# A change to a kernel

A Trainium2 kernel in raw Bass. Each change is traced through the code before it is run; then its result is given, and at the end why.

## The inputs

From the reference program:

~~~python
kernel_name = 'mk_adj_resnorm_d1_adj_r2_7bb461'
_drawn_inputs = setup_inputs
def setup_inputs(seed: int=0):
    np.random.seed(seed)
    _w = jnp.asarray
    def _rec_inputs():
        import jax
        import jax.numpy as jnp
        _gk = jax.random.key(seed)
        x = 7.22e-05 + 1 * jax.random.normal(jax.random.fold_in(_gk, 1), (16, 512, 512), jnp.float32)
        _w = (1.0 + jnp.arange(512, dtype=jnp.float32)) ** (-0.5)
        _w = _w / _w.mean()
        _pij = jnp.clip(0.0078125 * _w[:, None] * _w[None, :], 0.0, 1.0)
        _a = jax.random.uniform(jax.random.fold_in(_gk, 2), (512, 512)) < _pij
        _a = jnp.logical_or(_a, jnp.eye(512, dtype=bool))
        _af = _a.astype(jnp.float32)
        adj = _af
        return (x, adj)
    x, adj = _rec_inputs()
    def _L0_gnn_setup():
        import jax, jax.numpy as jnp
        import numpy as np
        EPS = 1e-08
        def _row_stochastic_causal(A, causal_mask):
            A = A * causal_mask
            deg = jnp.maximum(A.sum(axis=-1, keepdims=True), EPS)
            return A / deg
        key = jax.random.key(seed)
        k = jax.random.split(key, 5)
        B, N, D = (4, 1024, 512)
        s = 1.0 / np.sqrt(D)
        h = jax.random.normal(k[0], (B, N, D), dtype=jnp.float32)
        W_lang = jax.random.normal(k[1], (D, D), dtype=jnp.float32) * s
        W_grav = jax.random.normal(k[2], (D, D), dtype=jnp.float32) * s
        W_V = jax.random.normal(k[3], (D, D), dtype=jnp.float32) * s
        W_O = jax.random.normal(k[4], (D, D), dtype=jnp.float32) * s
        causal_mask = jnp.tril(jnp.ones((N, N), dtype=jnp.float32))
        gate_logit = jnp.zeros((), jnp.float32)
        log_sigma = jnp.zeros((), jnp.float32)
        return {'h': h, 'causal_mask': causal_mask, 'W_lang': W_lang, 'W_grav': W_grav, 'W_V': W_V, 'W_O': W_O, 'gate_logit': gate_logit, 'log_sigma': log_sigma}
    _L0_gnn_all = _L0_gnn_setup()
    _L0_gnn_in = {k: v for k, v in _L0_gnn_all.items() if k in ('W_lang', 'W_grav', 'W_V', 'W_O', 'gate_logit', 'log_sigma')}
    del _L0_gnn_all
    return {'x': x, 'adj': adj, 'L0_gnn_W_lang': _L0_gnn_in['W_lang'], 'L0_gnn_W_grav': _L0_gnn_in['W_grav'], 'L0_gnn_W_V': _L0_gnn_in['W_V'], 'L0_gnn_W_O': _L0_gnn_in['W_O'], 'L0_gnn_gate_logit': _L0_gnn_in['gate_logit'], 'L0_gnn_log_sigma': _L0_gnn_in['log_sigma']}
def setup_inputs(seed=0):
    import zlib
    import numpy as np
    out = dict(_drawn_inputs(seed))
    spreads = {}
    factors = {}
    for name, (base, spread) in spreads.items():
        noise = np.random.default_rng([zlib.crc32(name.encode()), seed]).standard_normal(out[name].shape)
        drawn = base * np.exp(spread * noise) if base else spread * noise
        out[name] = jnp.asarray(drawn.astype(out[name].dtype))
    for name, factor in factors.items():
        out[name] = (out[name] * factor).astype(out[name].dtype)
    return out
~~~

## The kernel

This version passes the check below. Parts that the changes do not touch are left out, as marked.

~~~python
from contextlib import ExitStack
import concourse.bass as bass
from concourse import mybir
ALU = mybir.AluOpType
ACT = mybir.ActivationFunctionType
F32 = mybir.dt.float32
F32R = mybir.dt.float32r
P = 128
EPS_DEG = 1e-8
EPS_NORM = 1e-8
EPS_LN = 1e-5
RING = 4
Q = 32
WARM_UP = 10
G_BLOCKS = [(0, 1, 2), (1, 2, 3), (2, 3), (0, 3)]
OFF_BLOCKS = [(i, j) for i in range(4) for j in G_BLOCKS[i] if j != i]
START = [(kind, k) for k in range(4) for kind in ("xT", "wgT")] + [("wlT", k) for k in range(4)]
PROLOGUE = ([("zg", k) for k in range(4)] + [("zl", k) for k in range(3)] + [("wvo", k) for k in range(4)]
            + [("zl", 3)] + [("u", k) for k in range(4)])
BATCH = ([("zg", 1, 0), ("hsq", 0, 0), ("zg", 1, 1), ("zg", 1, 2), ("zg", 1, 3), ("zl", 1, 0), ("r", 0, 0),
          ("zl", 1, 1), ("zl", 1, 2), ("zl", 1, 3), ("u", 1, 0), ("u", 1, 1), ("u", 1, 2), ("u", 1, 3)]
         + [("out", 0, i) for i in range(4)])
LAST = (BATCH[:10]
        + [("u", 1, 0), ("kT", 0, 0), ("kT", 0, 1), ("out", 0, 0), ("hsq", 1, 0), ("kT", 0, 2), ("kT", 0, 3),
           ("out", 0, 1), ("out", 0, 2), ("r", 1, 0), ("u", 1, 1), ("u", 1, 2), ("u", 1, 3), ("kT", 1, 0),
           ("out", 0, 3), ("kT", 1, 1), ("out", 1, 0), ("kT", 1, 2), ("out", 1, 1), ("kT", 1, 3), ("out", 1, 2),
           ("out", 1, 3)])
SPLIT = ("zg", "zl", "u", "kT")
def splits(tiles):
    return [t for t in tiles if t[0] in SPLIT]
class Stream:
# ... lines 32 to 35 left out
    def number(self, name):
        return self.tiles + self.place[name]
    def upto(self, name):
        return self.tiles + (self.place[name] + 1)
    def split_upto(self, name):
        return self.split + (self.place_split[name] + 1)
    def bank(self, name):
        return (self.first + self.place[name]) % RING
def graph_attention(nc, x, adj, w_lang, w_grav, w_v, w_o, gate_logit, log_sigma, out):
    B, N, D = x.shape
    T = N // P
    QN = P // Q
    assert N == D == 4 * P and B >= 4 and B % 2 == 0
    n_pro = len(PROLOGUE)
# ... lines 50 to 56 left out
    with ExitStack() as ctx:
        def sb(name, shape, dt=F32):
            return ctx.enter_context(nc.sbuf_tensor(name, shape, dt))
        def sem(name):
            return ctx.enter_context(nc.semaphore(name))
# ... lines 62 to 64 left out
        xT, zg, zl, kT = hi_lo("xT"), hi_lo("zg"), hi_lo("zl"), hi_lo("kT")
# ... lines 66 to 77 left out
        hsq = sb("hsq", [P, T])
        nsq = sb("nsq", [P, T])
# ... lines 80 to 100 left out
        g_bank = [ctx.enter_context(nc.psum_tensor(f"g_bank{i}", [P, N], F32)) for i in range(T)]
        ring = [ctx.enter_context(nc.psum_tensor(f"ring{i}", [P, N], F32)) for i in range(RING)]
# ... lines 103 to 110 left out
        neg_half_ready, scalar_exps, scalar_step = sem("neg_half_ready"), sem("scalar_exps"), sem("scalar_step")
        wv_hi, wv_split = sem("wv_hi"), sem("wv_split")
        table_loaded = sem("table_loaded")
        whole_transposed, whole_hi, whole_split = sem("whole_transposed"), sem("whole_hi"), sem("whole_split")
        stream_ready, hi_written, evacuated = sem("stream_ready"), sem("hi_written"), sem("evacuated")
        gg_rows, gg_diag, gg_off, gg_full = sem("gg_rows"), sem("gg_diag"), sem("gg_off"), sem("gg_full")
        gl_rows, gl_diag, gl_off, gl_full = sem("gl_rows"), sem("gl_diag"), sem("gl_off"), sem("gl_full")
        r_clamped, r_ready, mask_r_ready = sem("r_clamped"), sem("r_ready"), sem("mask_r_ready")
        first_mask_r_ready = sem("first_mask_r_ready")
        hsq_widened, r_widened = sem("hsq_widened"), sem("r_widened")
        exp_arg, exp_done, ag_masked, ag_scaled = sem("exp_arg"), sem("exp_done"), sem("ag_masked"), sem("ag_scaled")
        al_masked, k_ready = sem("al_masked"), sem("k_ready")
        deg_step = sem("deg_step")
        DEG_G, DEG_ALL = 3, 7
# ... lines 125 to 131 left out
        k_turned = nc.dram_tensor("k_turned", [T, P, N], F32).ap()
# ... lines 133 to 135 left out
        off_turned = nc.dram_tensor("off_turned", [2, P, len(OFF_BLOCKS) * P], F32).ap()
        off_by_part = off_turned.rearrange("g (b j) (d r) -> g d j b r", j=Q, d=QN)
        off_wide = off[:, :, :].rearrange("p s n -> p (s n)")
        block = ctx.enter_context(nc.Block())
        def all_batches(engine, batch, last_two):
            per, per_split = len(BATCH), len(splits(BATCH))
            with engine.Fori(0, (B - 2) // 2) as pair:
                for parity in range(2):
                    b = pair * 2 + parity
                    batch(b, parity, Stream(BATCH, b * per + n_pro, b * per_split + n_pro, parity * per % RING))
            b = B - 2
            last_two(b, Stream(LAST, b * per + n_pro, b * per_split + n_pro, 0))
        @block.sync
        def _(sp):
            def load_blocks(tile, blocks, loaded):
                for a in range(QN):
                    sp.dma_start(tile[a * Q:(a + 1) * Q, :, :].rearrange("j k (c i) -> j k c i", i=Q),
                                 blocks[a]).then_inc(loaded, 16)
            def store_rows(b, rows=y):
                for i in range(T):
                    sp.wait_ge(y_done, b * T + (i + 1))
                    sp.dma_start(out_rows[b][i], rows[:, i, :]).then_inc(stored, 16)
            def load_residual(b):
                sp.wait_ge(stored, b * (16 * T))
                sp.dma_start(y[:, :, :], x_rows[b]).then_inc(y_loaded, 16)
            for k in range(T):
                sp.dma_start(y[:, :, k * P:(k + 1) * P], x_rows[0][:, :, k * P:(k + 1) * P])\
                    .then_inc(x0_loaded[k], 16)
            sp.dma_start(wl_nat[:, :, :], natural(w_lang)).then_inc(wl_loaded, 16)
            sp.dma_start(wv_nat[:, :, :], natural(w_v)).then_inc(wv_loaded, 16)
            load_blocks(wo_blocks, w_o_blocks, wo_loaded)
            sp.dma_start(gate_in, gate_logit.to_broadcast([P, 1])).then_inc(scalars_loaded, 16)
            sp.dma_start(sig_in, log_sigma.to_broadcast([P, 1])).then_inc(scalars_loaded, 16)
            sp.dma_start(mask[:, :, :], natural(adj)).then_inc(adj_loaded, 16)
            sp.wait_ge(wv_split, T)
            load_blocks(xb, x_blocks[1], xb_loaded)
            def turn_off(which, b, rows_done):
                g = ("g", "l").index(which)
                sp.wait_ge(rows_done, b * T + T)
                sp.dma_start(off_turned[g], off_wide).then_inc(off_stored, 16)
                sp.wait_ge(off_stored, b * 32 + (g + 1) * 16)
                for d in range(QN):
                    sp.dma_start(off_wide[d * Q:(d + 1) * Q, :].rearrange("j (b r) -> j b r", b=QN),
                                 off_by_part[g, d]).then_inc(off_loaded, 16)
            def turn_k(b):
                for i in range(T):
                    sp.wait_ge(k_blocks, b * T + (i + 1))
                    sp.dma_start(k_turned[i], ag[:, i, :]).then_inc(k_stored[i], 16)
                    if i:
                        fetch_k(b, i - 1)
                fetch_k(b, T - 1)
            def fetch_k(b, i):
                sp.wait_ge(k_stored[i], b * 16 + 16)
                for d in range(QN):
                    sp.dma_start(al[d * Q:(d + 1) * Q, i, :].rearrange("j (b r) -> j b r", b=QN),
                                 k_by_part[i, d]).then_inc(k_loaded[i], 16)
            def load_x(b):
                sp.wait_ge(whole_transposed, b * T)
                load_blocks(xb, x_blocks[b], xb_loaded)
            def turns(b, residual=True):
                turn_off("g", b, gg_off)
                if residual:
                    load_residual(b)
                turn_off("l", b, gl_off)
                turn_k(b)
            def batch(b):
                load_x(b + 3)
                store_rows(b)
                turns(b + 1)
            def last_two(b, stream):
                sp.wait_ge(whole_transposed, b * T + 2 * T)
                sp.dma_start(y_last[:, :, :], x_rows[b + 1]).then_inc(y_last_loaded, 16)
                store_rows(b)
                store_rows(b + 1, y_last)
            load_x(2)
            turns(0, residual=False)
            with sp.Fori(0, B - 3) as step:
                batch(step)
            store_rows(B - 3)
            load_residual(B - 2)
            last_two(B - 2, None)
            sp.wait_ge(stored, 16 * T * B)
        @block.tensor
        def _(pe):
            def claim_bank(n):
                if not isinstance(n, int) or n >= RING:
                    pe.wait_ge(evacuated, n - (RING - 1))
            def transposed(bank, blocks):
                for j, blk in enumerate(blocks):
# ... lines 225 to 231 left out
            def product(psum, left, right):
                for k in range(T):
                    last = product_step(psum, left, right, k)
                return last
            def column_block(pair, i):
                return lambda k: tuple(t[:, k, i * P:(i + 1) * P] for t in pair)
            def whole_row(pair):
                return lambda k: tuple(t[:, k, :] for t in pair)
            def project(bank, kind, i):
                if kind == "zg":
                    last = product(bank[:, :], column_block(wgT, i), whole_row(xT))
                elif kind == "zl":
                    last = product(bank[:, :], column_block(wlT, i), whole_row(xT))
                else:
                    last = product(bank[:, :], column_block(xT, i), whole_row(wvo))
                last.then_inc(stream_ready, 1)
# ... lines 248 to 305 left out
            class Steps:
# ... lines 307 to 311 left out
                def gram_g(self, db, row_tiles=range(T)):
                    for i in row_tiles:
                        gram_row(zg, i, gg_rows)
                def gram_l(self, db):
                    for i in range(T):
                        pe.wait_ge(exp_arg, (self.b + db) * T + (i + 1))
                        gram_row(zl, i, gl_rows)
# ... lines 319 to 322 left out
                def hsq_as_rows(self, db):
                    pe.wait_ge(hsq_widened, (self.b + db) + 1)
                    self.column_as_rows("hsq", db, hsq_wide)
# ... lines 326 to 328 left out
                def r_as_rows(self, db):
                    pe.wait_ge(r_widened, (self.b + db) + 1)
                    self.column_as_rows("r", db, r_wide)
                def column_as_rows(self, kind, db, wide):
                    bank = self.begin((kind, db, 0))
                    nc.tensor.transpose(bank[:, 0:P], wide[:, :, :].rearrange("p s t -> p (s t)"), ident[:, :])\
                        .then_inc(stream_ready, 1)
                def project(self, kind, i):
                    bank = self.begin((kind, 1, i))
                    if (kind, i) == ("zg", 0):
                        pe.wait_ge(whole_split, self.b * T + 2 * T)
                    project(bank, kind, i)
                def transpose_k(self, db, i):
                    bank = self.begin(("kT", db, i))
                    pe.wait_ge(k_ready, (self.b + db) * T + (i + 1))
                    transposed(bank, [al[:, i, j * P:(j + 1) * P] for j in range(T)]).then_inc(stream_ready, 1)
                def aggregate(self, db, i, parity, by_dma=False):
                    bank = self.begin(("out", db, i))
                    if by_dma:
                        pe.wait_ge(kT_split, self.b * T + (i + 1))
                    else:
                        pe.wait_ge(evacuated, self.stream.upto(("kT", db, i)))
                    kT_i = [t[:, i, :].rearrange("p (k n) -> p k n", n=P) for t in kT]
                    product(bank[:, :], lambda k: tuple(t[:, k, :] for t in kT_i), whole_row(u[parity]))\
                        .then_inc(stream_ready, 1)
            def batch(b, parity, stream):
                s = Steps(b, stream)
                s.gram_g(0)
                s.project("zg", 0)
                s.hsq_as_rows(0)
                for i in range(1, T):
                    s.project("zg", i)
                s.gram_l(0)
                s.project("zl", 0)
                s.r_as_rows(0)
                for i in range(1, T):
                    s.project("zl", i)
                for i in range(T):
                    s.project("u", i)
                for i in range(T):
                    s.aggregate(0, i, parity, by_dma=True)
            def last_two(b, stream):
                s = Steps(b, stream)
                s.gram_g(0)
                s.project("zg", 0)
                s.mirror_g(0)
                for i in range(1, T):
                    s.project("zg", i)
                s.gram_l(0)
                s.project("zl", 0)
                s.mirror_l(0)
                s.r_as_rows(0)
                for i in range(1, T):
                    s.project("zl", i)
                s.project("u", 0)
                pe.wait_ge(evacuated, stream.upto(("zg", 1, T - 1)))
                pe.wait_ge(al_masked, b * T + T)
                s.gram_g(1, range(T - 1))
                s.transpose_k(0, 0)
                s.gram_g(1, [T - 1])
                s.transpose_k(0, 1)
                s.aggregate(0, 0, 0)
                s.mirror_g(1)
                s.transpose_k(0, 2)
                s.transpose_k(0, 3)
                s.aggregate(0, 1, 0)
                s.gram_l(1)
                s.aggregate(0, 2, 0)
                s.r_as_rows(1)
                s.mirror_l(1)
                s.project("u", 1)
                s.project("u", 2)
                s.project("u", 3)
                s.transpose_k(1, 0)
                s.aggregate(0, 3, 0)
                s.transpose_k(1, 1)
                pe.wait_ge(evacuated, stream.upto(("u", 1, T - 1)))
                for i in range(T):
                    s.aggregate(1, i, 1)
                    if i + 2 < T:
                        s.transpose_k(1, i + 2)
            all_batches(pe, batch, last_two)
        @block.scalar
        def _(act):
# ... lines 413 to 442 left out
            class Steps:
                def __init__(self, b, stream):
                    self.b, self.stream = b, stream
                def hi(self, kind, db, i, pair):
                    name = (kind, db, i)
                    split_hi(ring[self.stream.bank(name)], self.stream.upto(name), pair, i)
                def hi_k(self, i):
                    act.wait_ge(k_loaded[i], self.b * (16 * QN) + 16 * QN)
                    nc.scalar.activation(kT[0][:, i, :].rearrange("p (k b i) -> p k b i", k=T, i=Q),
                                         al[:, i, :].rearrange("p (b k i) -> p k b i", k=T, i=Q), ACT.Copy)\
                        .then_inc(kT_hi_written, 1)
                def copy_off(self, db, diag_read, done, row_tiles=range(T)):
                    for i in row_tiles:
                        mine = [s for s, (a, _) in enumerate(OFF_BLOCKS) if a == i]
                        j0 = OFF_BLOCKS[mine[0]][1]
                        act.wait_ge(diag_read, (self.b + db) * T + (i + 1))
                        nc.scalar.activation(off[:, mine[0]:mine[-1] + 1, :],
                                             g_bank[i][:, j0 * P:(j0 + len(mine)) * P]
                                             .rearrange("p (c n) -> p c n", n=P), ACT.Copy).then_inc(done, 1)
                def copy_mirrors(self, which, done):
                    act.wait_ge(off_loaded, self.b * (32 * QN) + (16 * QN) * (("g", "l").index(which) + 1))
                    mirrored = off_wide.rearrange("p (b s i) -> p s b i", b=QN, i=Q)
                    for j in (1, 2, 3, 0):
                        mine = [s for s, (_, c) in enumerate(OFF_BLOCKS) if c == j]
                        i0 = OFF_BLOCKS[mine[0]][0]
                        last = nc.scalar.activation(
                            g_bank[j][:, i0 * P:(i0 + len(mine)) * P].rearrange("p (s b i) -> p s b i", b=QN, i=Q),
                            mirrored[:, mine[0]:mine[-1] + 1, :, :], ACT.Copy)
                    last.then_inc(done, 1)
                def widen(self, db, ready, count, col, wide, done):
                    act.wait_ge(ready, count)
                    nc.scalar.activation(wide[:, :, :], col[:, :].unsqueeze(1).to_broadcast([P, P // T, T]),
                                         ACT.Copy).then_inc(done, 1)
                def widen_hsq(self, db):
                    self.widen(db, gg_diag, (self.b + db) * T + T, hsq, hsq_wide, hsq_widened)
                def widen_r(self, db):
                    self.widen(db, r_ready, (self.b + db) + 1, r, r_wide, r_widened)
                def exp(self, db, i):
                    act.wait_ge(exp_arg, (self.b + db) * T + (i + 1))
                    nc.scalar.activation(ag[:, i, :], ag[:, i, :], ACT.Exp, scale=inv_sigma2).then_inc(exp_done, 1)
                def scale_ag(self, db):
                    act.wait_ge(deg_step, (self.b + db) * DEG_ALL + DEG_G)
                    for i in range(T):
                        nc.scalar.activation(ag[:, i, :], ag[:, i, :], ACT.Copy, scale=scale_g[:, i:i + 1])\
                            .then_inc(ag_scaled, 1)
            def until_zl(s, by_dma=False):
                if not by_dma:
                    s.copy_off(0, gg_diag, gg_off)
                s.widen_hsq(0)
                s.hi("zg", 1, 0, zg)
                if by_dma:
                    s.copy_mirrors("g", gg_full)
                s.hi("zg", 1, 1, zg)
                s.exp(0, 0)
                s.exp(0, 1)
                s.exp(0, 2)
                s.hi("zg", 1, 2, zg)
                s.exp(0, 3)
                s.hi("zg", 1, 3, zg)
                if not by_dma:
                    s.copy_off(0, gl_diag, gl_off)
                s.widen_r(0)
                s.hi("zl", 1, 0, zl)
                if by_dma:
                    s.copy_mirrors("l", gl_full)
                s.hi("zl", 1, 1, zl)
                s.scale_ag(0)
                s.hi("zl", 1, 2, zl)
                s.hi("zl", 1, 3, zl)
            def batch(b, parity, stream):
                s = Steps(b, stream)
                until_zl(s, by_dma=True)
                for i in range(3):
                    s.hi("u", 1, i, u[1 - parity])
                s.hi_k(0)
                s.hi("u", 1, 3, u[1 - parity])
                s.hi_k(1)
                for k in range(T):
                    whole_hi_part(b + 2, k, xT)
                    if k + 2 < T:
                        s.hi_k(k + 2)
            def last_two(b, stream):
                s = Steps(b, stream)
                until_zl(s)
                s.hi("u", 1, 0, u[1])
                s.copy_off(1, gg_diag, gg_off, range(T - 1))
                s.hi("kT", 0, 0, kT)
                s.copy_off(1, gg_diag, gg_off, [T - 1])
                s.widen_hsq(1)
                s.hi("kT", 0, 1, kT)
                s.hi("kT", 0, 2, kT)
                s.hi("kT", 0, 3, kT)
                for i in range(T):
                    s.exp(1, i)
                s.copy_off(1, gl_diag, gl_off)
                s.widen_r(1)
                s.scale_ag(1)
                s.hi("u", 1, 1, u[1])
                s.hi("u", 1, 2, u[1])
                s.hi("u", 1, 3, u[1])
                s.hi("kT", 1, 0, kT)
                for i in range(1, T):
                    s.hi("kT", 1, i, kT)
            all_batches(act, batch, last_two)
        @block.vector
        def _(dve):
# ... lines 549 to 562 left out
            def x_transpose(b, k):
                if k == 0:
                    dve.wait_ge(xb_loaded, b * (16 * QN))
                whole_transpose(b, k, xb)
# ... lines 567 to 601 left out
            class Steps:
                def __init__(self, b, stream):
                    self.b, self.stream = b, stream
                def rows(self, db, i):
                    return (self.b + db) * T + (i + 1)
                def lo(self, kind, db, i, pair):
                    name = (kind, db, i)
                    split_lo(ring[self.stream.bank(name)], self.stream.split_upto(name), pair, i)
                def diagonals(self, db, rows_done, factor, col, done, row_tiles=range(T), turned=None):
                    for i in row_tiles:
                        dve.wait_ge(rows_done, self.rows(db, i))
                        nc.vector.scalar_tensor_tensor(
                            out=diag_out[:, i, :], in0=g_bank[i][:, i * P:(i + 1) * P], scalar=factor,
                            in1=ident[:, :], op0=ALU.mult, op1=ALU.mult, accum_out=col[:, i:i + 1])\
                            .then_inc(done, 1)
                        if turned is not None:
                            mine = [s for s, (a, _) in enumerate(OFF_BLOCKS) if a == i]
                            j0 = OFF_BLOCKS[mine[0]][1]
                            nc.vector.transpose(
                                off_wide.rearrange("p (d s i) -> p s d i", d=QN, i=Q)[:, mine[0]:mine[-1] + 1],
                                g_bank[i][:, j0 * P:(j0 + len(mine)) * P]).then_inc(turned, 1)
                def repeat_row(self, kind, db):
                    bank = ring[self.stream.bank((kind, db, 0))]
                    dve.wait_ge(stream_ready, self.stream.upto((kind, db, 0)))
                    nc.vector.memset(wait_carrier[:, ("hsq", "r").index(kind)], 0.0)
                    for t in range(T):
                        last = nc.vector.stream_shuffle(row[:, t * P:(t + 1) * P], bank[:, 0:P], [t] * Q)
                    last.then_inc(evacuated, 1)
                def exponent(self, db, i):
                    nc.vector.scalar_tensor_tensor(
                        out=ag[:, i, :], in0=g_bank[i][:, :], scalar=hsq[:, i:i + 1], in1=row[:, :],
                        op0=ALU.subtract, op1=ALU.subtract).then_inc(exp_arg, 1)
                def exponents_row(self, db):
                    self.repeat_row("hsq", db)
                    self.exponents_full(db)
                def exponents_full(self, db):
                    dve.wait_ge(gg_full, (self.b + db) + 1)
                    dve.wait_ge(evacuated, self.stream.upto(("hsq", db, 0)))
                def mask_ag(self, db, i):
                    dve.wait_ge(exp_done, self.rows(db, i))
                    nc.vector.scalar_tensor_tensor(
                        out=ag[:, i, :], in0=ag[:, i, :], scalar=1.0, in1=mask[:, i, :],
                        op0=ALU.min, op1=ALU.mult, accum_out=sum_g[:, i:i + 1]).then_inc(ag_masked, 1)
                def scale_of_ag(self, db):
                    dve.wait_ge(ag_masked, self.rows(db, T - 1))
                    step = (self.b + db) * DEG_ALL
                    nc.vector.tensor_scalar_max(deg[:, 0, :], sum_g[:, :], EPS_DEG).then_inc(deg_step, 1)
                    dve.wait_ge(deg_step, step + 1)
                    nc.vector.reciprocal(deg[:, 1, :], deg[:, 0, :]).then_inc(deg_step, 1)
                    dve.wait_ge(deg_step, step + 2)
                    nc.vector.tensor_scalar_mul(scale_g[:, :], deg[:, 1, :], w_g).then_inc(deg_step, 1)
                def clamp_norms(self, db):
                    dve.wait_ge(gl_diag, self.rows(db, T - 1))
                    nc.vector.tensor_scalar_max(nsq_max[:, :], nsq[:, :], EPS_NORM * EPS_NORM)\
                        .then_inc(r_clamped, 1)
                def scale_first_mask(self, db):
                    dve.wait_ge(evacuated, self.stream.upto(("r", db, 0)))
                    nc.vector.tensor_tensor(mask_r[:, 0, :], mask[:, 0, :], row[:, :], ALU.mult)\
                        .then_inc(first_mask_r_ready, 1)
                def mask_al(self, db, i):
                    if i == 0:
                        dve.wait_ge(gl_full, (self.b + db) + 1)
                    if db == 0:
                        dve.wait_ge(mask_r_ready, self.rows(0, i))
                    elif i == 0:
                        dve.wait_ge(first_mask_r_ready, 1)
                    else:
                        dve.wait_ge(mask_r_ready, (self.b + db) * T + i)
                    nc.vector.scalar_tensor_tensor(
                        out=al[:, i, :], in0=g_bank[i][:, :], scalar=0.0, in1=mask_r[:, i, :],
                        op0=ALU.max, op1=ALU.mult, accum_out=sum_l[:, i:i + 1]).then_inc(al_masked, 1)
                def scale_of_al(self, db, first=0, end=T, earlier=0):
                    dve.wait_ge(al_masked, self.rows(db, end - 1))
                    step = (self.b + db) * DEG_ALL + (earlier * (DEG_ALL - DEG_G))
                    c = slice(first, end)
                    nc.vector.tensor_tensor(deg[:, 2, c], sum_l[:, c], r[:, c], ALU.mult).then_inc(deg_step, 1)
                    dve.wait_ge(deg_step, step + 4)
                    nc.vector.tensor_scalar_max(deg[:, 3, c], deg[:, 2, c], EPS_DEG).then_inc(deg_step, 1)
                    dve.wait_ge(deg_step, step + 5)
                    nc.vector.reciprocal(deg[:, 4, c], deg[:, 3, c]).then_inc(deg_step, 1)
                    dve.wait_ge(deg_step, step + 6)
                    nc.vector.scalar_tensor_tensor(out=scale_l[:, c], in0=deg[:, 4, c], scalar=w_l, in1=r[:, c],
                                                   op0=ALU.mult, op1=ALU.mult).then_inc(deg_step, 1)
                    dve.wait_ge(deg_step, step + 7)
                def combine(self, db, i):
                    dve.wait_ge(ag_scaled, self.rows(db, i))
                    nc.vector.scalar_tensor_tensor(
                        out=al[:, i, :], in0=al[:, i, :], scalar=scale_l[:, i:i + 1], in1=ag[:, i, :],
                        op0=ALU.mult, op1=ALU.add).then_inc(k_ready, 1)
                def turn_k(self, i):
                    dve.wait_ge(k_ready, self.rows(0, i))
                    nc.vector.transpose(ag[:, i, :].rearrange("p (d k i) -> p k d i", d=QN, i=Q), al[:, i, :])\
                        .then_inc(k_blocks, 1)
                def lo_k(self, i):
                    dve.wait_ge(kT_hi_written, self.rows(0, i))
                    nc.vector.tensor_tensor(kT[1][:, i, :].rearrange("p (k b i) -> p k b i", k=T, i=Q),
                                            al[:, i, :].rearrange("p (b k i) -> p k b i", k=T, i=Q),
                                            kT[0][:, i, :].bitcast(F32).rearrange("p (k b i) -> p k b i", k=T, i=Q),
                                            ALU.subtract).then_inc(kT_split, 1)
                def y(self, db):
                    return y_last if db else y
                def residual(self, db, i):
                    name, y_b = ("out", db, i), self.y(db)
                    if i == 0:
                        if db:
                            dve.wait_ge(y_last_loaded, 16)
                        else:
                            dve.wait_ge(y_loaded, self.b * 16)
                    dve.wait_ge(stream_ready, self.stream.upto(name))
                    nc.vector.tensor_tensor(y_b[:, i, :], ring[self.stream.bank(name)][:, :], y_b[:, i, :], ALU.add)\
                        .then_inc(evacuated, 1)
                def row_sums(self, db, i):
                    y_b = self.y(db)
                    dve.wait_ge(evacuated, self.stream.upto(("out", db, i)))
                    nc.vector.bn_stats(bn[:, i, :], y_b[:, i, :]).then_inc(bn_written, 1)
                def statistics(self, db, i):
                    dve.wait_ge(mask_ready, 1)
                    dve.wait_ge(bn_written, self.rows(db, i))
                    nc.vector.bn_aggr(mv[:, i, :], bn[:, i, :]).then_inc(moments, 1)
                    dve.wait_ge(moments, self.rows(db, i))
                    nc.vector.tensor_scalar_add(var_eps[:, i:i + 1], mv[:, i, 1:2], EPS_LN).then_inc(var_ready, 1)
                def normalise(self, db, i):
                    dve.wait_ge(rstd_ready, self.rows(db, i))
                    nc.vector.tensor_scalar(self.y(db)[:, i, :], self.y(db)[:, i, :], mv[:, i, 0:1], rstd[:, i:i + 1],
                                            ALU.subtract, ALU.mult).then_inc(y_done, 1)
            def until_zl(s, by_dma=False):
                s.diagonals(0, gg_rows, 0.5, hsq, gg_diag, turned=gg_off if by_dma else None)
                s.lo("zg", 1, 0, zg)
                s.repeat_row("hsq", 0)
                s.lo("zg", 1, 1, zg)
                s.exponents_full(0)
                for i in range(T):
                    s.exponent(0, i)
                s.mask_ag(0, 0)
                s.mask_ag(0, 1)
                s.lo("zg", 1, 2, zg)
                s.mask_ag(0, 2)
                s.lo("zg", 1, 3, zg)
                s.mask_ag(0, 3)
                s.scale_of_ag(0)
                s.diagonals(0, gl_rows, 1.0, nsq, gl_diag, turned=gl_off if by_dma else None)
                s.clamp_norms(0)
                s.lo("zl", 1, 0, zl)
                s.repeat_row("r", 0)
                s.lo("zl", 1, 1, zl)
                s.mask_al(0, 0)
                s.mask_al(0, 1)
                s.lo("zl", 1, 2, zl)
                s.mask_al(0, 2)
                s.mask_al(0, 3)
                s.scale_of_al(0)
            def batch(b, parity, stream):
                s = Steps(b, stream)
                u_next = u[1 - parity]
                until_zl(s, by_dma=True)
                s.combine(0, 0)
                s.lo("zl", 1, 3, zl)
                s.turn_k(0)
                s.combine(0, 1)
                s.lo("u", 1, 0, u_next)
                s.turn_k(1)
                s.combine(0, 2)
                s.combine(0, 3)
                s.turn_k(2)
                s.turn_k(3)
                s.lo("u", 1, 1, u_next)
                s.lo("u", 1, 2, u_next)
                s.lo_k(0)
                x_transpose(b + 2, 0)
                s.lo("u", 1, 3, u_next)
                s.lo_k(1)
                for i in range(T):
                    if i + 1 < T:
                        x_transpose(b + 2, i + 1)
                    whole_lo_part(b + 2, i, xT)
                    s.residual(0, i)
                    s.row_sums(0, i)
                    if i + 2 < T:
                        s.lo_k(i + 2)
                    s.statistics(0, i)
                    if i:
                        s.normalise(0, i - 1)
                s.normalise(0, T - 1)
            def last_two(b, stream):
                s = Steps(b, stream)
                until_zl(s)
                s.lo("zl", 1, 3, zl)
                s.lo("u", 1, 0, u[1])
                for i in range(T):
                    s.combine(0, i)
                s.diagonals(1, gg_rows, 0.5, hsq, gg_diag, range(T - 1))
                s.lo("kT", 0, 0, kT)
                s.diagonals(1, gg_rows, 0.5, hsq, gg_diag, [T - 1])
                s.lo("kT", 0, 1, kT)
# ... lines 796 to 853 left out
        def _(pool):
            nc.gpsimd.memset(neg_half[:, :], -0.5).then_inc(neg_half_ready, 1)
            nc.gpsimd.memset(ident[:, :], 0.0).then_inc(ident_cleared, 1)
            pool.wait_ge(ident_cleared, 1)
            nc.gpsimd.affine_select(out=ident[:, :], in_=ident[:, :], compare_op=ALU.not_equal, fill=1.0, base=0,
                                    pattern=[[-1, P]], channel_multiplier=1).then_inc(ident_ready, 1)
            for k in range(T):
                pool.wait_ge(wv_hi, k + 1)
                nc.gpsimd.tensor_tensor(wv[1][:, k, :], wv_nat[:, k, :], wv[0][:, k, :].bitcast(F32),
                                        ALU.subtract).then_inc(wv_split, 1)
            pool.wait_ge(adj_loaded, 16)
            nc.gpsimd.affine_select(out=mask[:, :, :], in_=mask[:, :, :], compare_op=ALU.not_equal, fill=0.0,
                                    base=0, pattern=[[P, T], [-1, N]], channel_multiplier=1).then_inc(mask_ready, 1)
            pool.wait_ge(neg_half_ready, 1)
            pool.wait_ge(mask_ready, 1)
            def inverse_norms(b):
                pool.wait_ge(r_clamped, b + 1)
                nc.gpsimd.tensor_tensor(r[:, :], nsq_max[:, :], neg_half[:, :], ALU.pow).then_inc(r_ready, 1)
            def scale_mask(stream, db, first=0):
                pool.wait_ge(evacuated, stream.upto(("r", db, 0)))
                for i in range(first, T):
                    nc.gpsimd.tensor_tensor(mask_r[:, i, :], mask[:, i, :], row[:, :], ALU.mult)\
                        .then_inc(mask_r_ready, 1)
            def inverse_deviations(b, row_tiles=range(T)):
                for i in row_tiles:
                    pool.wait_ge(var_ready, b * T + (i + 1))
                    nc.gpsimd.tensor_tensor(rstd[:, i:i + 1], var_eps[:, i:i + 1], neg_half[:, 0:1], ALU.pow)\
                        .then_inc(rstd_ready, 1)
            def batch(b, parity, stream):
                inverse_norms(b)
                scale_mask(stream, 0)
                inverse_deviations(b)
            def last_two(b, stream):
                inverse_norms(b)
                scale_mask(stream, 0)
                inverse_deviations(b, range(2))
                inverse_norms(b + 1)
                scale_mask(stream, 1, first=1)
                inverse_deviations(b, [2, 3])
                inverse_deviations(b + 1)
            all_batches(pool, batch, last_two)
_INS = ["x", "adj", "L0_gnn_W_lang", "L0_gnn_W_grav", "L0_gnn_W_V", "L0_gnn_W_O", "L0_gnn_gate_logit",
        "L0_gnn_log_sigma"]
def kernel(**inputs):
# ... lines 898 to 903 left out
    for name in _INS:
# ... lines 905 to 908 left out
        args.append(nc.dram_tensor(f"in_{name}_dram", a.shape, _mybir.dt.from_np(a.dtype), kind="ExternalInput").ap())
    shape = arrays["in_x_dram"].shape
    args.append(nc.dram_tensor("out_0_dram", shape, _mybir.dt.float32, kind="ExternalOutput").ap())
# ... lines 912 to 915 left out
~~~

## The check

Each version is built for the chip and then run in the instruction-level simulator with its race detector on. The run must end, and the outputs must be finite and agree with the reference within bounds. A version can fail by a data race, a semaphore race, a deadlock, NaN or inf, wrong values, a read of memory that it has not written, or a refusal by the build. The simulator fills memory that was never written with NaN and refuses most reads of bytes that still belong to an earlier tile. The race detector takes semaphore waits and drains, with what follows from them, as order. Queue order serves between TensorE's matmuls and transposes, except in the row-tile case below; on another engine it does not order a compute instruction's write after an earlier compute instruction's read, whatever the distance. It also counts as data races, when nothing orders them, two engines on one PSUM bank and 32-partition quadrant, reads included; two matmuls from different row tiles of one tiling mode into one bank and quadrant; and two Pool instructions in which different Q7 cores both read or both write the same 16 partitions, the cores being counted from each operand's start partition. A wait on an engine's compute instruction covers its earlier compute instructions. Most reads of SBUF or PSUM bytes last written under another tensor's name are refused, padding included.

## Change 1, to the kernel above

~~~diff
--- before.py
+++ after.py
@@ -17,10 +17,10 @@
 START = [(kind, k) for k in range(4) for kind in ("xT", "wgT")] + [("wlT", k) for k in range(4)]
 PROLOGUE = ([("zg", k) for k in range(4)] + [("zl", k) for k in range(3)] + [("wvo", k) for k in range(4)]
             + [("zl", 3)] + [("u", k) for k in range(4)])
-BATCH = ([("zg", 1, 0), ("hsq", 0, 0), ("zg", 1, 1), ("zg", 1, 2), ("zg", 1, 3), ("zl", 1, 0), ("r", 0, 0),
+BATCH = ([("zg", 1, 0), ("hsq", 0, 0), ("zg", 1, 1), ("zg", 1, 2), ("zg", 1, 3), ("r", 0, 0), ("zl", 1, 0),
           ("zl", 1, 1), ("zl", 1, 2), ("zl", 1, 3), ("u", 1, 0), ("u", 1, 1), ("u", 1, 2), ("u", 1, 3)]
          + [("out", 0, i) for i in range(4)])
-LAST = (BATCH[:10]
+LAST = (BATCH[:5] + [BATCH[6], BATCH[5]] + BATCH[7:10]
         + [("u", 1, 0), ("kT", 0, 0), ("kT", 0, 1), ("out", 0, 0), ("hsq", 1, 0), ("kT", 0, 2), ("kT", 0, 3),
            ("out", 0, 1), ("out", 0, 2), ("r", 1, 0), ("u", 1, 1), ("u", 1, 2), ("u", 1, 3), ("kT", 1, 0),
            ("out", 0, 3), ("kT", 1, 1), ("out", 1, 0), ("kT", 1, 2), ("out", 1, 1), ("kT", 1, 3), ("out", 1, 2),
@@ -114,6 +114,7 @@
         whole_transposed, whole_hi, whole_split = sem("whole_transposed"), sem("whole_hi"), sem("whole_split")
         stream_ready, hi_written, evacuated = sem("stream_ready"), sem("hi_written"), sem("evacuated")
         gg_rows, gg_diag, gg_off, gg_full = sem("gg_rows"), sem("gg_diag"), sem("gg_off"), sem("gg_full")
+        gg_copied, gl_copied = sem("gg_copied"), sem("gl_copied")
         gl_rows, gl_diag, gl_off, gl_full = sem("gl_rows"), sem("gl_diag"), sem("gl_off"), sem("gl_full")
         r_clamped, r_ready, mask_r_ready = sem("r_clamped"), sem("r_ready"), sem("mask_r_ready")
         first_mask_r_ready = sem("first_mask_r_ready")
@@ -139,10 +140,8 @@
         block = ctx.enter_context(nc.Block())
         def all_batches(engine, batch, last_two):
             per, per_split = len(BATCH), len(splits(BATCH))
-            with engine.Fori(0, (B - 2) // 2) as pair:
-                for parity in range(2):
-                    b = pair * 2 + parity
-                    batch(b, parity, Stream(BATCH, b * per + n_pro, b * per_split + n_pro, parity * per % RING))
+            for b in range(B - 2):
+                batch(b, b % 2, Stream(BATCH, b * per + n_pro, b * per_split + n_pro, b * per % RING))
             b = B - 2
             last_two(b, Stream(LAST, b * per + n_pro, b * per_split + n_pro, 0))
         @block.sync
@@ -192,28 +191,21 @@
             def load_x(b):
                 sp.wait_ge(whole_transposed, b * T)
                 load_blocks(xb, x_blocks[b], xb_loaded)
-            def turns(b, residual=True):
+            def batch(b, parity, stream):
                 turn_off("g", b, gg_off)
-                if residual:
+                load_x(b + 2)
+                turn_off("l", b, gl_off)
+                if b:
                     load_residual(b)
-                turn_off("l", b, gl_off)
                 turn_k(b)
-            def batch(b):
-                load_x(b + 3)
                 store_rows(b)
-                turns(b + 1)
             def last_two(b, stream):
+                load_residual(b)
                 sp.wait_ge(whole_transposed, b * T + 2 * T)
                 sp.dma_start(y_last[:, :, :], x_rows[b + 1]).then_inc(y_last_loaded, 16)
                 store_rows(b)
                 store_rows(b + 1, y_last)
-            load_x(2)
-            turns(0, residual=False)
-            with sp.Fori(0, B - 3) as step:
-                batch(step)
-            store_rows(B - 3)
-            load_residual(B - 2)
-            last_two(B - 2, None)
+            all_batches(sp, batch, last_two)
             sp.wait_ge(stored, 16 * T * B)
         @block.tensor
         def _(pe):
@@ -356,12 +348,12 @@
                 s.gram_g(0)
                 s.project("zg", 0)
                 s.hsq_as_rows(0)
-                for i in range(1, T):
-                    s.project("zg", i)
+                s.project("zg", 1)
+                s.project("zg", 2)
                 s.gram_l(0)
-                s.project("zl", 0)
+                s.project("zg", 3)
                 s.r_as_rows(0)
-                for i in range(1, T):
+                for i in range(T):
                     s.project("zl", i)
                 for i in range(T):
                     s.project("u", i)
@@ -459,16 +451,15 @@
                         nc.scalar.activation(off[:, mine[0]:mine[-1] + 1, :],
                                              g_bank[i][:, j0 * P:(j0 + len(mine)) * P]
                                              .rearrange("p (c n) -> p c n", n=P), ACT.Copy).then_inc(done, 1)
-                def copy_mirrors(self, which, done):
+                def copy_mirrors(self, which, done, banks):
                     act.wait_ge(off_loaded, self.b * (32 * QN) + (16 * QN) * (("g", "l").index(which) + 1))
                     mirrored = off_wide.rearrange("p (b s i) -> p s b i", b=QN, i=Q)
-                    for j in (1, 2, 3, 0):
+                    for j in banks:
                         mine = [s for s, (_, c) in enumerate(OFF_BLOCKS) if c == j]
                         i0 = OFF_BLOCKS[mine[0]][0]
-                        last = nc.scalar.activation(
+                        nc.scalar.activation(
                             g_bank[j][:, i0 * P:(i0 + len(mine)) * P].rearrange("p (s b i) -> p s b i", b=QN, i=Q),
-                            mirrored[:, mine[0]:mine[-1] + 1, :, :], ACT.Copy)
-                    last.then_inc(done, 1)
+                            mirrored[:, mine[0]:mine[-1] + 1, :, :], ACT.Copy).then_inc(done, 1)
                 def widen(self, db, ready, count, col, wide, done):
                     act.wait_ge(ready, count)
                     nc.scalar.activation(wide[:, :, :], col[:, :].unsqueeze(1).to_broadcast([P, P // T, T]),
@@ -480,38 +471,30 @@
                 def exp(self, db, i):
                     act.wait_ge(exp_arg, (self.b + db) * T + (i + 1))
                     nc.scalar.activation(ag[:, i, :], ag[:, i, :], ACT.Exp, scale=inv_sigma2).then_inc(exp_done, 1)
-                def scale_ag(self, db):
+                def scale_ag(self, db, row_tiles=range(T)):
                     act.wait_ge(deg_step, (self.b + db) * DEG_ALL + DEG_G)
-                    for i in range(T):
+                    for i in row_tiles:
                         nc.scalar.activation(ag[:, i, :], ag[:, i, :], ACT.Copy, scale=scale_g[:, i:i + 1])\
                             .then_inc(ag_scaled, 1)
-            def until_zl(s, by_dma=False):
-                if not by_dma:
-                    s.copy_off(0, gg_diag, gg_off)
+            def batch(b, parity, stream):
+                s = Steps(b, stream)
                 s.widen_hsq(0)
                 s.hi("zg", 1, 0, zg)
-                if by_dma:
-                    s.copy_mirrors("g", gg_full)
                 s.hi("zg", 1, 1, zg)
+                s.copy_mirrors("g", gg_copied, range(T))
                 s.exp(0, 0)
+                s.hi("zg", 1, 2, zg)
                 s.exp(0, 1)
                 s.exp(0, 2)
-                s.hi("zg", 1, 2, zg)
                 s.exp(0, 3)
+                s.widen_r(0)
+                s.scale_ag(0, range(2))
                 s.hi("zg", 1, 3, zg)
-                if not by_dma:
-                    s.copy_off(0, gl_diag, gl_off)
-                s.widen_r(0)
+                s.scale_ag(0, range(2, T))
                 s.hi("zl", 1, 0, zl)
-                if by_dma:
-                    s.copy_mirrors("l", gl_full)
-                s.hi("zl", 1, 1, zl)
-                s.scale_ag(0)
-                s.hi("zl", 1, 2, zl)
-                s.hi("zl", 1, 3, zl)
-            def batch(b, parity, stream):
-                s = Steps(b, stream)
-                until_zl(s, by_dma=True)
+                s.copy_mirrors("l", gl_copied, range(T))
+                for i in range(1, T):
+                    s.hi("zl", 1, i, zl)
                 for i in range(3):
                     s.hi("u", 1, i, u[1 - parity])
                 s.hi_k(0)
@@ -523,7 +506,23 @@
                         s.hi_k(k + 2)
             def last_two(b, stream):
                 s = Steps(b, stream)
-                until_zl(s)
+                s.copy_off(0, gg_diag, gg_off)
+                s.widen_hsq(0)
+                s.hi("zg", 1, 0, zg)
+                s.exp(0, 0)
+                s.hi("zg", 1, 1, zg)
+                s.exp(0, 1)
+                s.exp(0, 2)
+                s.hi("zg", 1, 2, zg)
+                s.exp(0, 3)
+                s.hi("zg", 1, 3, zg)
+                s.copy_off(0, gl_diag, gl_off)
+                s.widen_r(0)
+                s.hi("zl", 1, 0, zl)
+                s.hi("zl", 1, 1, zl)
+                s.scale_ag(0)
+                s.hi("zl", 1, 2, zl)
+                s.hi("zl", 1, 3, zl)
                 s.hi("u", 1, 0, u[1])
                 s.copy_off(1, gg_diag, gg_off, range(T - 1))
                 s.hi("kT", 0, 0, kT)
@@ -627,7 +626,11 @@
                     for t in range(T):
                         last = nc.vector.stream_shuffle(row[:, t * P:(t + 1) * P], bank[:, 0:P], [t] * Q)
                     last.then_inc(evacuated, 1)
-                def exponent(self, db, i):
+                def exponent(self, db, i, copied=False):
+                    if copied:
+                        dve.wait_ge(gg_copied, self.rows(db, i))
+                        if i == 0:
+                            dve.wait_ge(evacuated, self.stream.upto(("hsq", db, 0)))
                     nc.vector.scalar_tensor_tensor(
                         out=ag[:, i, :], in0=g_bank[i][:, :], scalar=hsq[:, i:i + 1], in1=row[:, :],
                         op0=ALU.subtract, op1=ALU.subtract).then_inc(exp_arg, 1)
@@ -635,7 +638,7 @@
                     self.repeat_row("hsq", db)
                     self.exponents_full(db)
                 def exponents_full(self, db):
-                    dve.wait_ge(gg_full, (self.b + db) + 1)
+                    dve.wait_ge(gg_full, db + 1)
                     dve.wait_ge(evacuated, self.stream.upto(("hsq", db, 0)))
                 def mask_ag(self, db, i):
                     dve.wait_ge(exp_done, self.rows(db, i))
@@ -658,9 +661,13 @@
                     dve.wait_ge(evacuated, self.stream.upto(("r", db, 0)))
                     nc.vector.tensor_tensor(mask_r[:, 0, :], mask[:, 0, :], row[:, :], ALU.mult)\
                         .then_inc(first_mask_r_ready, 1)
-                def mask_al(self, db, i):
-                    if i == 0:
-                        dve.wait_ge(gl_full, (self.b + db) + 1)
+                def mask_al(self, db, i, copied=False):
+                    if copied:
+                        dve.wait_ge(gl_copied, self.rows(db, T - 1))
+                    elif db == 0 and self.b < B - 2:
+                        pass
+                    elif i == 0:
+                        dve.wait_ge(gl_full, db + 1)
                     if db == 0:
                         dve.wait_ge(mask_r_ready, self.rows(0, i))
                     elif i == 0:
@@ -724,52 +731,52 @@
                     dve.wait_ge(rstd_ready, self.rows(db, i))
                     nc.vector.tensor_scalar(self.y(db)[:, i, :], self.y(db)[:, i, :], mv[:, i, 0:1], rstd[:, i:i + 1],
                                             ALU.subtract, ALU.mult).then_inc(y_done, 1)
-            def until_zl(s, by_dma=False):
-                s.diagonals(0, gg_rows, 0.5, hsq, gg_diag, turned=gg_off if by_dma else None)
+            def batch(b, parity, stream):
+                s = Steps(b, stream)
+                u_next = u[1 - parity]
+                s.diagonals(0, gg_rows, 0.5, hsq, gg_diag, turned=gg_off)
                 s.lo("zg", 1, 0, zg)
                 s.repeat_row("hsq", 0)
                 s.lo("zg", 1, 1, zg)
-                s.exponents_full(0)
-                for i in range(T):
-                    s.exponent(0, i)
+                for i in range(T):
+                    s.exponent(0, i, copied=True)
                 s.mask_ag(0, 0)
+                s.lo("zg", 1, 2, zg)
+                s.diagonals(0, gl_rows, 1.0, nsq, gl_diag, [0], turned=gl_off)
                 s.mask_ag(0, 1)
-                s.lo("zg", 1, 2, zg)
                 s.mask_ag(0, 2)
+                s.diagonals(0, gl_rows, 1.0, nsq, gl_diag, [1], turned=gl_off)
+                s.mask_ag(0, 3)
+                s.diagonals(0, gl_rows, 1.0, nsq, gl_diag, [2], turned=gl_off)
+                s.scale_of_ag(0)
+                s.diagonals(0, gl_rows, 1.0, nsq, gl_diag, [3], turned=gl_off)
+                s.clamp_norms(0)
                 s.lo("zg", 1, 3, zg)
-                s.mask_ag(0, 3)
-                s.scale_of_ag(0)
-                s.diagonals(0, gl_rows, 1.0, nsq, gl_diag, turned=gl_off if by_dma else None)
-                s.clamp_norms(0)
+                s.repeat_row("r", 0)
                 s.lo("zl", 1, 0, zl)
-                s.repeat_row("r", 0)
+                s.mask_al(0, 0, copied=True)
+                s.mask_al(0, 1)
                 s.lo("zl", 1, 1, zl)
-                s.mask_al(0, 0)
-                s.mask_al(0, 1)
-                s.lo("zl", 1, 2, zl)
                 s.mask_al(0, 2)
                 s.mask_al(0, 3)
                 s.scale_of_al(0)
-            def batch(b, parity, stream):
-                s = Steps(b, stream)
-                u_next = u[1 - parity]
-                until_zl(s, by_dma=True)
                 s.combine(0, 0)
-                s.lo("zl", 1, 3, zl)
+                s.lo("zl", 1, 2, zl)
                 s.turn_k(0)
                 s.combine(0, 1)
-                s.lo("u", 1, 0, u_next)
+                s.combine(0, 2)
                 s.turn_k(1)
-                s.combine(0, 2)
                 s.combine(0, 3)
                 s.turn_k(2)
+                s.lo("zl", 1, 3, zl)
                 s.turn_k(3)
+                s.lo("u", 1, 0, u_next)
                 s.lo("u", 1, 1, u_next)
+                s.lo_k(0)
                 s.lo("u", 1, 2, u_next)
-                s.lo_k(0)
+                s.lo_k(1)
                 x_transpose(b + 2, 0)
                 s.lo("u", 1, 3, u_next)
-                s.lo_k(1)
                 for i in range(T):
                     if i + 1 < T:
                         x_transpose(b + 2, i + 1)
@@ -784,8 +791,31 @@
                 s.normalise(0, T - 1)
             def last_two(b, stream):
                 s = Steps(b, stream)
-                until_zl(s)
+                s.diagonals(0, gg_rows, 0.5, hsq, gg_diag)
+                s.lo("zg", 1, 0, zg)
+                s.exponents_row(0)
+                for i in range(T):
+                    s.exponent(0, i)
+                s.lo("zg", 1, 1, zg)
+                s.mask_ag(0, 0)
+                s.mask_ag(0, 1)
+                s.lo("zg", 1, 2, zg)
+                s.mask_ag(0, 2)
+                s.lo("zg", 1, 3, zg)
+                s.mask_ag(0, 3)
+                s.scale_of_ag(0)
+                s.diagonals(0, gl_rows, 1.0, nsq, gl_diag)
+                s.clamp_norms(0)
+                s.lo("zl", 1, 0, zl)
+                s.repeat_row("r", 0)
+                s.lo("zl", 1, 1, zl)
+                s.lo("zl", 1, 2, zl)
+                s.mask_al(0, 0)
+                s.mask_al(0, 1)
                 s.lo("zl", 1, 3, zl)
+                s.mask_al(0, 2)
+                s.mask_al(0, 3)
+                s.scale_of_al(0)
                 s.lo("u", 1, 0, u[1])
                 for i in range(T):
                     s.combine(0, i)
~~~

### Trace

**Step 1. The hunks.**
- `BATCH` swaps `("r",0,0)` and `("zl",1,0)`. `LAST` swaps them back through `BATCH[6], BATCH[5]`.
- Two new semaphores, `gg_copied` and `gl_copied`.
- `all_batches` becomes a Python loop with bank start `b * per % RING`.
- Sync: `batch` is now `turn_off g`, `load_x(b+2)`, `turn_off l`, `load_residual(b)` if b, `turn_k`, `store_rows`. `last_two` takes `load_residual`.
- PE: `gram_l(0)` moves between zg 2 and zg 3, and `r_as_rows` comes before zl 0.
- ACT: `copy_mirrors` takes `banks` and increments per bank. `scale_ag` takes row tiles. `until_zl` is written out twice with new orders.
- DVE: `exponent` and `mask_al` gain `copied`. The `gg_full`/`gl_full` waits become `db + 1`. `diagonals` for l is interleaved with `mask_ag`. The orders of `lo`, `combine`, `turn_k` and `lo_k` change, and `last_two` is expanded.

**Step 2. Ring numbers.** B=16, T=4, per=4+1+4+1+4+4=18, n_pro=4+3+4+1+4=16, splits 12. The old bank start `parity*18%4` is 0 or 2; the new `18b%4` is 0, 2, 0, 2 and so on. For b=14, 252%4=0, which matches the 0 passed to `LAST`. `LAST` opens zg0, hsq, zg1, zg2, zg3, zl0, r, zl1, zl2, zl3, the same as before.

**Step 3. Does each engine follow the new tile order?** PE batch: zg0, hsq, zg1, zg2, (gram_l), zg3, r, zl0..3, u0..3, out0..3. That is `BATCH`. DVE evacuates zg0, hsq, zg1, zg2, zg3, r, zl0, zl1, zl2, zl3, u0..u3, outs, in the same order, so every `evacuated` count means the tile it names. ACT splits zg0..3, zl0..3, u0..3 in order. In `last_two`, DVE runs zg0, hsq (in `exponents_row`), zg1..3, zl0, r, zl1..3, which is `LAST`. Pool waits for `stream.upto(("r",0,0))` = tiles+6, and r is DVE's sixth evacuation.

**Step 4. Can the batch deadlock in its first half?** PE zg2 is place 3 and needs `evacuated >= tiles`. `gram_l` row i needs `exp_arg` b*4+i+1. DVE exponent i needs `gg_copied` b*4+i+1. ACT reaches the mirrors after hi zg0 and zg1, both issued by PE before `gram_l`. The mirrors need `off_loaded`, hence `gg_off` b*4+4, the first DVE work of the batch. DVE's lo zg2 needs hi zg2, which ACT runs after exp 0. ACT's `widen_r` needs `r_ready`, hence `clamp_norms`. DVE reaches that with exp 0..3 and hi zg2 only, all earlier on ACT. `scale_ag(0, range(2))` needs `deg_step` 7b+3, from `scale_of_ag`, also earlier. PE zg3 (place 4) needs tiles+1, which is zg0. There is no cycle.

**Step 5. Second half.** hi zl0 needs PE r, then zl0; place 6 needs tiles+3, satisfied by zg1. `copy_mirrors("l")` needs sync's `turn_off("l")`, behind `load_x(b+2)`. That waits `whole_transposed >= (b+2)*4`, reached when batch b-1 (or the prologue, for b=0) has transposed x[b+1]. zl3 (place 9) needs tiles+6, the r tile. `turn_k(3)` follows lo zl3, whose hi ACT runs without needing k. `lo_k(1)` before lo u3 is the suspicious pair: `hi_k(1)` follows hi u3, and PE u3 (place 13) needs tiles+10, zl3, already evacuated. `lo_k(0)` needs hi u2; u2 needs tiles+9, zl2. Both go through.

**Step 6. Sync counts.** `load_x` covers x 2..15 for b=0..13, as before. `load_residual` runs for b=1..13 and then 14, so `y_loaded` is 16b when batch b's `residual` waits `self.b * 16`. Its wait `stored >= 64b` is met by `store_rows(b-1)`. For b=0, y still holds x[0]. `y_last` keeps its wait at 64. One batch's `off_loaded` is 128 (64 for g, 64 for l), each group issued after the previous one was consumed. No intermediate count is used.

**Step 7. `off_wide` reuse.** Could the earlier l transposes overwrite blocks that ACT still reads for g? The first l diagonal follows `exponent(0,3)`, which waited `gg_copied` b*4+4, the last mirror. In the other direction, next batch's g transposes follow `dve.wait_ge(gl_copied, self.rows(db, T - 1))`, again all four mirrors. `diag_out` is reused under the same wait.

**Step 8. PSUM banks.** `OFF_BLOCKS` is (0,1),(0,2),(1,2),(1,3),(2,3),(3,0), so targets 0..3 have slots {5},{0},{1,2},{3,4}. All contiguous. ACT writes bank j only after all four diagonals and transposes, through `off_loaded`. Exponent j reads after its own increment, and `gram_l` row j writes after `exp_arg` j+1. ACT on bank 3 beside PE on bank 0 touches different banks. The later `mask_al` calls carry no mirror wait (`pass`), but `mask_al(0, 0, copied=True)` waited for all four.

**Step 9. DVE self-hazards.** `row`: exponents read it, then `repeat_row("r")` writes it. In between, `mask_ag(0,3)` waits exp_done b*4+4, which ACT raises after exp_arg b*4+4. The next hsq write follows `mask_al`'s waits on `mask_r_ready` up to b*4+4, covering Pool's reads. `hsq` read by exponent: `gg_copied` leads through `off_loaded` and `gg_off` to the diagonals. The new row reaches exponent through the `evacuated` wait at i=0. `turn_k(i)` rewrites ag after `k_ready` i+1, which covers `combine(i)`'s read. ACT's in-place scaling follows `deg_step`, so after all masks.

**Step 10. The changed full counts.** Formerly ACT gave 14 increments of `gg_full` and `gl_full`, and the last two waits were 15 and 16, so the mirrors on PE must supply one each. Those 14 are gone, leaving 1 and 2, and `db + 1` is 1 and 2. For b=14, `self.b < B - 2` is false, so the `gl_full` wait is kept. The bodies of `mirror_g`, `mirror_l`, `begin`, `gram_row`, `split_hi`, `split_lo`, `whole_transpose` and part of DVE's `last_two` are left out.

**Step 11. `last_two` order.** DVE does the exponents before lo zg1, and ACT does exp 0 before hi zg1. Exponents need `gg_full` 1 and the hsq evacuation, neither of which depends on zg1's split. PE zg1..zg3 need at most tiles+1. On the l side DVE does lo zl0, r, zl1, zl2 and then the masks. PE zl3 needs tiles+6, zl0. ACT hi zl1 before `scale_ag` waits on nothing later. It runs through.

**Step 12. gram_l earlier on PE.** Is zl complete? The `exp_arg` wait covers DVE's earlier zl lows, which follow the hi parts. zl0's new split waits for a PE product issued after `gram_l`. `x_transpose(b+2,0)` now comes after `lo_k(1)`, which follows hi u3, so its order is only stronger.

**Step 13. Weighing.** No fault was found. The riskiest new access is the early l transpose into `off_wide`, closed by `dve.wait_ge(gg_copied, self.rows(db, i))` at i=3. What remains is hidden code that might wait on the old full counts. The forecast is that the version passes.

Verdict before the run: it passes the check (chance of passing: 87 in 100).

### Result

The version passed the check. It also gave the right result on a Trainium2 chip.

## Why change 1 passed

A near version failed with a data race:

~~~text
PsumBankConflict: PSUM bank conflict (core 0): PE WRITE(ring0) and the earlier Activation READ(ring0) both use PSUM bank 4, partitions 0-31, and nothing orders them: the earlier instruction is Activation instruction #63 and engine PE is only synchronized with Activation instructions through #60.
Prior Instruction I-6319 : ACT Activation wait:S[stream_ready]>=21 out=[dt.float32r@zg_hi_set+1536:[[2048, 128], [1, 512]]] in=[dt.float32@ring0_set:[[512, 128], [1, 512]], 0, 1, 0] func=ActivationFunctionType.Copy  update:S[hi_written]++1
[cut]
~~~

From that version to this one:

~~~diff
--- before.py
+++ after.py
@@ -752,6 +752,6 @@
                 s.diagonals(0, gl_rows, 1.0, nsq, gl_diag, [3], turned=gl_off)
                 s.clamp_norms(0)
+                s.lo("zg", 1, 3, zg)
                 s.repeat_row("r", 0)
-                s.lo("zg", 1, 3, zg)
                 s.lo("zl", 1, 0, zl)
                 s.mask_al(0, 0, copied=True)
~~~

The easiest thing to break was the `evacuated` count, which carries no tile name. In the new `BATCH`, `("zg",1,3)` is place 4 and `("r",0,0)` place 5. The next tile in zg3's bank is zl2 (place 8), for which `claim_bank` waits for `n - (RING - 1)` = tiles+5. That protects the bank (bank 0 in even batches, bank 2 in odd ones) only if the fifth evacuation is zg3's. The line that keeps it so is `s.lo("zg", 1, 3, zg)` before `s.repeat_row("r", 0)`. The lo part follows ACT's hi read of the same bank, so its count covers that read too.

The near version had these two lines the other way round. `repeat_row` waits only for `stream_ready` and then raises `evacuated`, so r supplied the fifth count. The message fits: the Activation read waits for `stream_ready>=21`, which is 16+4+1, zg3 of batch 0, and writes `zg_hi` at +1536, row tile 3, from ring0. The PE write is likely zl2's, since the message does not name its instruction. PE was ordered only after Activation instruction #60, and the read is #63.

The counting rule comes from the code. The conflict rule comes from the message, and the Trainium skill's PSUM page says the same: two engines on one bank and quadrant at once are a hardware error.

The trace in hindsight. The forecast was right. Step 3 decided it: it matched DVE's evacuations, zg3 before r, to `BATCH` one by one, which is exactly what the near version broke. Step 13 ranks `off_wide` as the riskiest access instead, but step 3 had already closed the count.

Step 4 is false in "with exp 0..3 and hi zg2 only": before `clamp_norms`, DVE also needs hi zg0, hi zg1, `widen_hsq` and the four g mirrors from ACT. All stand before `widen_r` there, so no cycle follows.

Step 3 rests partly on the unprinted `split_lo` raising `evacuated`, step 10 on `mirror_g` and `mirror_l`. The pass settles the doubt about hidden waits on the old full counts.

To carry over. When a change reorders tiles in a ring whose banks are freed by one shared count, list the consumer's increments in issue order beside the producer's tile order. Check that the count each bank claim waits for is raised by the tile in that bank, after every engine's read of it.
